# A change to a kernel

A Trainium2 kernel in raw Bass. Each change is traced through the code before it is run; then its result is given, and at the end why.

## The reference

~~~python
import numpy as np
import jax
import jax.numpy as jnp
def _softmax(x, axis=-1):
    return jax.nn.softmax(x, axis=axis)
def _gelu(x):
    return jax.nn.gelu(x, approximate=True)
def _silu(x):
    return jax.nn.silu(x)
def _sigmoid(x):
    return jax.nn.sigmoid(x)
def _layernorm(x, axis=-1, eps=1e-5):
    m = jnp.mean(x, axis=axis, keepdims=True)
    v = jnp.var(x, axis=axis, keepdims=True)
    return (x - m) / jnp.sqrt(v + eps)
def _scatter_add(tgt, idx, src, axis=0):
    return tgt.at[idx].add(src)
def _segment_sum(src, seg, n):
    return jax.ops.segment_sum(src, seg, n)
kernel_name = 'mk_conv_seq_d1_conv_nchw512_bafcd7'
def setup_inputs(seed: int = 0):
    np.random.seed(seed)
    _w = jnp.asarray
    def _rec_inputs():
        import jax
        import jax.numpy as jnp
        _gk = jax.random.key(seed)
        x = -0.000125 + 0.9999 * jax.random.normal(jax.random.fold_in(_gk, 1), (16, 512, 64, 64), jnp.float32)
        return x
    x = _rec_inputs()
    def _L0_conv_setup():
        import jax, jax.numpy as jnp
        import numpy as np
        from jax import lax
        IN_DIM = 512
        MID = IN_DIM // 2
        HEADS = 8
        B, H, W = (16, 64, 64)
        BN_EPS = 1e-05
        NORM_EPS = 1e-12
        key = jax.random.key(seed)
        ks = jax.random.split(key, 16)
        r = lambda k, shape, s=0.02: jax.random.normal(k, shape, dtype=jnp.float32) * s
        return {'x': jax.random.normal(ks[0], (B, IN_DIM, H, W), dtype=jnp.float32), 'reduce_w': r(ks[1], (MID, IN_DIM)), 'reduce_b': jnp.zeros((MID,), jnp.float32), 'dw_w': r(ks[2], (MID, 1, 3, 3), 0.1), 'dw_b': jnp.zeros((MID,), jnp.float32), 'bn_gamma': jnp.ones((MID,), jnp.float32), 'bn_beta': jnp.zeros((MID,), jnp.float32), 'bn_mean': r(ks[3], (MID,), 0.1), 'bn_var': jnp.ones((MID,), jnp.float32), 'gate_w1': r(ks[4], (MID // 8, MID)), 'gate_b1': jnp.zeros((MID // 8,), jnp.float32), 'gate_w2': r(ks[5], (MID, MID // 8)), 'gate_b2': jnp.zeros((MID,), jnp.float32), 'temperature': jnp.ones((HEADS, 1, 1), jnp.float32), 'post_w': r(ks[6], (IN_DIM, 2 * MID)), 'post_b': jnp.zeros((IN_DIM,), jnp.float32)}
    _L0_conv_all = _L0_conv_setup()
    _L0_conv_in = {k: v for k, v in _L0_conv_all.items() if k in ('reduce_w', 'reduce_b', 'dw_w', 'dw_b', 'bn_gamma', 'bn_beta', 'bn_mean', 'bn_var', 'gate_w1', 'gate_b1', 'gate_w2', 'gate_b2', 'temperature', 'post_w', 'post_b', )}
    del _L0_conv_all
    return {
        "x": x,
        "L0_conv_reduce_w": _L0_conv_in["reduce_w"],
        "L0_conv_reduce_b": _L0_conv_in["reduce_b"],
        "L0_conv_dw_w": _L0_conv_in["dw_w"],
        "L0_conv_dw_b": _L0_conv_in["dw_b"],
        "L0_conv_bn_gamma": _L0_conv_in["bn_gamma"],
        "L0_conv_bn_beta": _L0_conv_in["bn_beta"],
        "L0_conv_bn_mean": _L0_conv_in["bn_mean"],
        "L0_conv_bn_var": _L0_conv_in["bn_var"],
        "L0_conv_gate_w1": _L0_conv_in["gate_w1"],
        "L0_conv_gate_b1": _L0_conv_in["gate_b1"],
        "L0_conv_gate_w2": _L0_conv_in["gate_w2"],
        "L0_conv_gate_b2": _L0_conv_in["gate_b2"],
        "L0_conv_temperature": _L0_conv_in["temperature"],
        "L0_conv_post_w": _L0_conv_in["post_w"],
        "L0_conv_post_b": _L0_conv_in["post_b"],
    }
def reference(x, L0_conv_reduce_w, L0_conv_reduce_b, L0_conv_dw_w, L0_conv_dw_b, L0_conv_bn_gamma, L0_conv_bn_beta, L0_conv_bn_mean, L0_conv_bn_var, L0_conv_gate_w1, L0_conv_gate_b1, L0_conv_gate_w2, L0_conv_gate_b2, L0_conv_temperature, L0_conv_post_w, L0_conv_post_b):
    import jax
    import jax.numpy as jnp
    def _L0_conv_ref(x, reduce_w, reduce_b, dw_w, dw_b, bn_gamma, bn_beta, bn_mean, bn_var, gate_w1, gate_b1, gate_w2, gate_b2, temperature, post_w, post_b):
        import jax, jax.numpy as jnp
        import numpy as np
        from jax import lax
        IN_DIM = 512
        MID = IN_DIM // 2
        HEADS = 8
        B, H, W = (16, 64, 64)
        BN_EPS = 1e-05
        NORM_EPS = 1e-12
        Bsz, C, Hh, Ww = x.shape
        xr = jnp.einsum('bchw,oc->bohw', x, reduce_w) + reduce_b[:, None, None]
        xr = lax.conv_general_dilated(xr, dw_w, (1, 1), 'SAME', feature_group_count=MID, dimension_numbers=('NCHW', 'OIHW', 'NCHW'))
        xr = xr + dw_b[:, None, None]
        inv = bn_gamma / jnp.sqrt(bn_var + BN_EPS)
        xr = (xr - bn_mean[:, None, None]) * inv[:, None, None] + bn_beta[:, None, None]
        xr = jax.nn.relu(xr)
        fft_feat = jnp.fft.fft2(xr, norm='ortho')
        HWn = Hh * Ww
        qkv = fft_feat.reshape(Bsz, HEADS, MID // HEADS, HWn)
        nrm = jnp.sqrt(jnp.sum(jnp.abs(qkv) ** 2, axis=-1, keepdims=True))
        qn = qkv / jnp.maximum(nrm, NORM_EPS)
        attn = jnp.einsum('bhcn,bhdn->bhcd', qn, qn)
        attn = attn * temperature
        attn = jax.nn.softmax(attn.real, axis=-1)
        out = jnp.einsum('bhcd,bhdn->bhcn', attn, qkv.real)
        out = out.reshape(Bsz, MID, Hh, Ww).astype(jnp.complex64)
        out = jnp.fft.ifft2(out, norm='ortho').real
        g = jnp.mean(xr, axis=(-2, -1))
        g = jax.nn.relu(g @ gate_w1.T + gate_b1)
        g = jax.nn.sigmoid(g @ gate_w2.T + gate_b2)
        gated = g[:, :, None, None] * xr
        fwm = jnp.fft.ifft2(fft_feat * jnp.fft.fft2(gated)).real
        fused = jnp.concatenate([out, fwm], axis=1)
        y = jnp.einsum('bchw,oc->bohw', fused, post_w) + post_b[:, None, None] + x
        return y
    def _gn(v, G=32, eps=1e-5):
        B_, C_, H_, W_ = v.shape
        g = v.reshape(B_, G, C_ // G, H_, W_)
        m = jnp.mean(g, axis=(2, 3, 4), keepdims=True)
        s = jnp.var(g, axis=(2, 3, 4), keepdims=True)
        return ((g - m) / jnp.sqrt(s + eps)).reshape(v.shape)
    def _ln_c(v, eps=1e-6):
        m = jnp.mean(v, axis=1, keepdims=True)
        s = jnp.var(v, axis=1, keepdims=True)
        return (v - m) / jnp.sqrt(s + eps)
    def _ln_t(v, eps=1e-5):
        m = jnp.mean(v, axis=-1, keepdims=True)
        s = jnp.var(v, axis=-1, keepdims=True)
        return (v - m) / jnp.sqrt(s + eps)
    def _to_tokens(v):
        B_, C_, H_, W_ = v.shape
        return v.reshape(B_, C_, H_ * W_).transpose(0, 2, 1)
    def _from_tokens(t, like):
        B_, C_, H_, W_ = like.shape
        return t.transpose(0, 2, 1).reshape(B_, C_, H_, W_)
    x = _L0_conv_ref(x, L0_conv_reduce_w, L0_conv_reduce_b, L0_conv_dw_w, L0_conv_dw_b, L0_conv_bn_gamma, L0_conv_bn_beta, L0_conv_bn_mean, L0_conv_bn_var, L0_conv_gate_w1, L0_conv_gate_b1, L0_conv_gate_w2, L0_conv_gate_b2, L0_conv_temperature, L0_conv_post_w, L0_conv_post_b)
    return x
_drawn_inputs = setup_inputs
def setup_inputs(seed=0):
    import zlib
    import numpy as np
    out = dict(_drawn_inputs(seed))
    spreads = {'L0_conv_reduce_b': (0.0, 0.1),
     'L0_conv_dw_b': (0.0, 0.1),
     'L0_conv_bn_gamma': (1.0, 0.2),
     'L0_conv_bn_beta': (0.0, 0.1),
     'L0_conv_bn_var': (1.0, 0.2),
     'L0_conv_gate_b1': (0.0, 0.8),
     'L0_conv_gate_b2': (0.0, 0.481),
     'L0_conv_temperature': (1.0, 0.6),
     'L0_conv_post_b': (0.0, 0.1)}
    factors = {'L0_conv_reduce_w': 6.675, 'L0_conv_gate_w1': 8.0, 'L0_conv_gate_w2': 8.0}
    for name, (base, spread) in spreads.items():
        noise = np.random.default_rng([zlib.crc32(name.encode()), seed]).standard_normal(out[name].shape)
        drawn = base * np.exp(spread * noise) if base else spread * noise
        out[name] = jnp.asarray(drawn.astype(out[name].dtype))
    for name, factor in factors.items():
        out[name] = (out[name] * factor).astype(out[name].dtype)
    return out
~~~

## The kernel

This version passes the check below. Parts that the changes do not touch are left out, as marked.

~~~python
from contextlib import ExitStack
import numpy as np
import concourse.bass as bass
from concourse import mybir
F32 = mybir.dt.float32
F32R = mybir.dt.float32r
ALU = mybir.AluOpType
ACT = mybir.ActivationFunctionType
AX_X = mybir.AxisListType.X
P = 128
S = 64
CH = 512
NCH = S * S // CH
BN_EPS = 1e-5
NORM_EPS = 1e-12
TAPS = [0, 1, 2, 3, 5, 6, 7, 8]
CONV_ROWS = 16
NCONV = S // CONV_ROWS
CONV_OPS = len(TAPS) * 2
CONV_EARLY = 16
CONV_PER_POST = [4, 3]
TSLOTS = 4
PSLOTS = 3
def fourier_matrices():
# ... lines 25 to 38 left out
    d2s = lane.reshape(P, P)
    d3 = np.block([[c, s], [-s, c]])
    back = np.stack([2 * c[:32, :], -2 * s[:32, :]], axis=1)
    back[0, 0, :], back[0, 1, :] = 1 / 8, alt
    unlane = np.zeros((2, S, 2, S))
    for r in range(2):
        unlane[0, 32 * r:32 * r + 32, r, :] = back[:, 0, :]
        unlane[1, 32 * r:32 * r + 32, r, :] = back[:, 1, :]
    d3s = unlane.reshape(P, P)
    d4 = np.einsum("krw,ab->krabw", back, eye2).reshape(P, P)
    return np.stack([d1, d2, d2s, d3, d3s, d4], axis=1).astype(np.float32)
D1, D2, D2S, D3, D3S, D4 = range(6)
def conv_before(p):
    return min(CONV_EARLY + sum(CONV_PER_POST[n % 2] for n in range(p)), CONV_OPS * NCONV)
def unit_order(with_next):
    order = [("CS", 0), ("T1", 0), ("R1", 0)]
    next_chunk = 0
    def reduce_next():
        nonlocal next_chunk
        if with_next:
            order.append(("A", next_chunk))
        next_chunk += 1
    for i in range(1, 8):
        order.append(("T1", i))
        order.append(("D1", i - 1))
        if i % 4 < 3:
            order.append(("R1", i))
        if i in (2, 4, 6):
            reduce_next()
    order += [("D1", 7)]
    for j in range(8 + 3):
        if j < 8:
            order.append(("T2", j))
        if 1 <= j < 9:
            order.append(("D2", j - 1))
        if 2 <= j < 10:
            order.append(("T3", j - 2))
        if 3 <= j:
            order.append(("D3", j - 3))
        if j in (1, 3, 6, 8):
            reduce_next()
    order += [("W", 0), ("T4", 0), ("T4", 1)]
    reduce_next()
    order += [("D4", 0)]
    for i in range(8):
        if 1 <= i < 7:
            order.append(("T4", i + 1))
        order.append(("P0", i))
        if i + 1 < 8:
            order.append(("D4", i + 1))
        order.append(("P1", i))
    assert next_chunk == NCH
    return order
def build(nc, x, reduce_wt, dw, channel, bias_out, gate_w1t, gate_b1, gate_w2t, post_wt, fourier, identity, out):
    B = x.shape[0]
    KT = x.shape[1] // P
    CT = reduce_wt.shape[2] // P
    HG = gate_w1t.shape[2]
    order, order_last = unit_order(True), unit_order(False)
    PRE = NCH
    PER = len(order)
    assert PER % PSLOTS == 0
    place = {u: n for n, u in enumerate(order)}
    place_last = {u: n for n, u in enumerate(order_last)}
    transposed = {u: n for n, u in enumerate([u for u in order if u[0] in ("T1", "R1", "T2", "T3", "T4")])}
    used_by = {"T1": "D1", "R1": "D1", "T2": "D2", "T3": "D3", "T4": "D4"}
    made = list(transposed)
    for n, u in enumerate(made):
        if n >= TSLOTS:
            v = made[n - TSLOTS]
            for pl in (place, place_last):
                assert pl[(used_by[v[0]], v[1])] < pl[u]
    with ExitStack() as ctx:
        def sb(name, shape, dt=F32):
            return ctx.enter_context(nc.sbuf_tensor(name, shape, dt))
        def psum(name, shape):
            return ctx.enter_context(nc.psum_tensor(name, shape, F32))
        def sem(name):
            return ctx.enter_context(nc.semaphore(name))
        padded = sb("padded", [P, CT, S + 2, S + 2])
        xr = sb("xr", [P, CT, S + 1, S])
        EW = (S // 2 + 1) * S + 2
        eh = sb("eh", [P, CT, EW], F32R)
        el = sb("el", [P, CT, EW], F32R)
        Y = sb("Y", [P, CT, S, S])
        wrh = sb("wrh", [P, KT, CT * P], F32R)
        wrl = sb("wrl", [P, KT, CT * P], F32R)
        pw1 = sb("pw1", [P, CT, KT * P])
        pwh = sb("pwh", [P, CT, KT * P], F32R)
        pwl = sb("pwl", [P, CT, KT * P], F32R)
        wah = sb("wah", [P, CT, KT * P], F32R)
        wal = sb("wal", [P, CT, KT * P], F32R)
# ... lines 131 to 133 left out
        tt = sb("tt", [P, TSLOTS, 1024])
        fxh = sb("fxh", [P, 2 * CT, CH], F32R)
        fxl = sb("fxl", [P, 2 * CT, CH], F32R)
        packed = sb("packed", [P, 2, 2])
        Z = sb("Z", [P, 8, 3, S])
        xs = sb("xs", [P, 2, KT, CH])
        edge = sb("edge", [P, CT, S // 2])
        z0 = sb("z0", [P, KT, S // 2])
# ... lines 142 to 175 left out
        pw_raw = tt[:, 1].rearrange("p (t n) -> p t n", t=CT)
        pslot = psum("pslot", [P, PSLOTS, 1024])
        pgram = psum("pgram", [P, 512])
        psmall = psum("psmall", [P, 512])
# ... lines 180 to 216 left out
        def position(u, b, last):
            return PRE + (place_last if last else place)[u] + PER * b
        def slot(u, last):
            return (PRE + (place_last if last else place)[u]) % PSLOTS
        def wait_filled(eng, u, b, last=False):
            eng.wait_ge(filled, position(u, b, last) + 1)
        def wait_emptied(eng, u, b, last=False):
            n = PRE + (place_last if last else place)[u]
            eng.wait_ge(emptied[n % PSLOTS], n // PSLOTS + 1 + (PER // PSLOTS) * b)
        block = ctx.enter_context(nc.Block())
        def conv_view(ct, j, tap):
            dy, dx = tap // 3, tap % 3
            r = CONV_ROWS * j + dy
            return padded[:, ct, r:r + CONV_ROWS, dx:dx + S]
        def conv_out(ct, j):
            return xr[:, ct, CONV_ROWS * j:CONV_ROWS * (j + 1), 0:S]
        SMALL_STEPS = {}
        SMALL_NAMES = ["tot", "tsq", "nmaxed", "rn", "rnt", "rdiag0", "rdiag", "edge0", "edge1", "gplus", "gate",
                       "scores", "nmax", "rsum", "attn"]
        SMALL_WEIGHTS = [1, 1, 1, 1, 1, 1, 1, 1, 1, 1, 1, 19, 1, 1, 8]
        at = 0
# ... lines 238 to 240 left out
        SMALL_PER = at
        def small_at(name, b):
            return SMALL_STEPS[name] + SMALL_PER * b
        E_PER = 2 * 3 * CT
        MIRRORED_PER = 5 * CT
        def mirrored_at(i):
            return MIRRORED_PER // CT * (i // 4) + (2, 3, 5)[i % 4]
        XS_PER = 16 * (NCH // 2)
        RES_PER = 32 * (NCH // 2)
        @block.sync
        def _(sp):
            for dst, src in ((wr_raw, reduce_wt), (dw_sb[:], dw), (cv[:], channel), (po_b[:], bias_out),
                             (g1_sb[:], gate_w1t), (g2_sb[:], gate_w2t), (gb1[:], gate_b1),
                             (pw1[:], post_wt[:, 0:CT]), (pw_raw, post_wt[:, CT:2 * CT]),
                             (dft[:], fourier), (ident[:], identity)):
                sp.dma_start(dst, src).then_inc(consts_in, 16)
            def pixels(t, b, start, n):
                return t[b].rearrange("(t p) h w -> p t (h w)", p=P)[:, :, start:start + n]
            def load_x(b, k):
                sp.dma_start(xs[:, k % 2], pixels(x, b, CH * k, CH)).then_inc(xs_full[k % 2], 16)
            HALF = CH // 2
            LOWER = S * S // 2
            def rows(t, b, k, half, a):
                return pixels(t, b, HALF * k + LOWER * a, HALF)[:, 2 * half:2 * half + 2]
            def summed(k, half, a):
                return xs[:, k % 2, 2 * half:2 * half + 2, HALF * a:HALF * (a + 1)]
            def load_res(b, k, half):
                for a in range(2):
                    sp.dma_start(summed(k, half, a), rows(x, b, k, half, a)).then_inc(res_full[half][k % 2], 16)
# ... lines 270 to 273 left out
            def batch(b, last, more):
                if not last:
                    for k in range(2, NCH):
                        sp.wait_ge(x_low, k - 1 + NCH * (b + 1))
                        load_x(b + 1, k)
                    for k in range(2):
                        sp.wait_ge(x_low, NCH - 1 + k + NCH * (b + 1))
                        for half in range(2):
                            load_res(b, k, half)
                for k in range(NCH):
                    for half in range(2):
                        wait_emptied(sp, (f"P{half}", k), b, last)
                        for a in range(2):
                            sp.dma_start(rows(out, b, k, half, a),
                                         summed(k, half, a)).then_inc(stored[half][k % 2], 16)
                        n = 2 * k + half - 1
                        if n >= 0 and n // 2 + 2 < NCH:
                            kb, hb = n // 2, n % 2
                            sp.wait_ge(stored[hb][kb % 2], 32 * (kb // 2 + 1) + RES_PER * b)
                            load_res(b, kb + 2, hb)
                for k in range(2):
                    for half in range(2):
                        sp.wait_ge(stored[half][k], RES_PER * (b + 1))
                    if more:
                        load_x(b + 2, k)
# ... lines 299 to 301 left out
            with sp.Fori(0, B - 2) as b:
                batch(b, False, True)
            batch(B - 2, False, False)
            for k in range(2):
                for half in range(2):
                    load_res(B - 1, k, half)
            batch(B - 1, True, False)
        @block.gpsimd
        def _(pool):
            nc.gpsimd.memset(padded[:, :, 0:S + 2:S + 1, :], 0.0).then_inc(cleared, 1)
            nc.gpsimd.memset(padded[:, :, 1:S + 1, 0:S + 2:S + 1], 0.0).then_inc(cleared, 1)
            nc.gpsimd.memset(attn[:], 0.0).then_inc(cleared, 1)
            nc.gpsimd.memset(ones[:], 1.0).then_inc(cleared, 1)
        @block.tensor
        def _(pe):
            pe.wait_ge(consts_in, 16 * 11)
            pe.wait_ge(cleared, 4)
            def split_product(dst, w, v, first=True, last=True):
                for n, (a, c) in enumerate(((0, 0), (0, 1), (1, 0))):
                    mm = nc.tensor.matmul(dst, w[a], v[c], start=first and n == 0, stop=last and n == 2,
                                          skip_group_check=True)
                return mm
            def reduce_chunk(k, slot_k, x_count):
                pe.wait_ge(x_low, x_count)
                for m in range(CT):
                    for t in range(KT):
                        cols = slice(P * m, P * (m + 1))
                        mm = split_product(pslot[:, slot_k, CH * m:CH * (m + 1)], (wrh[:, t, cols], wrl[:, t, cols]),
                                           (fxh[:, t, :], fxl[:, t, :]), t == 0, t == KT - 1)
                mm.then_inc(filled, 1)
            pe.wait_ge(prep_act, 3)
            pe.wait_ge(prep_dve, 6)
            for k in range(NCH):
                if k >= PSLOTS:
                    pe.wait_ge(emptied[k % PSLOTS], k // PSLOTS)
                reduce_chunk(k, k % PSLOTS, k + 1)
            def rows_of(image, ct, row, n):
                return image[:, ct].rearrange("p h w -> p (h w)")[:, S * row:S * (row + n)]
            def batch(b, last):
                pl = place_last if last else place
                def begin(u, *sources):
                    n = PRE + pl[u]
                    need = {n % PSLOTS: n // PSLOTS}
                    for v in sources:
                        m = PRE + pl[v]
                        need[m % PSLOTS] = max(need.get(m % PSLOTS, 0), m // PSLOTS + 1)
                    for k in sorted(need):
                        pe.wait_ge(emptied[k], need[k] + (PER // PSLOTS) * b)
                    return n % PSLOTS
                def transposes(u, part, tiles=8, sources=()):
                    k = begin(u, *sources)
                    for n in range(tiles):
                        t = nc.tensor.transpose(pslot[:, k, P * n:P * (n + 1)], part(n), ident[:])
                    t.then_inc(filled, 1)
                def transform(u, source, matrix, more=None):
                    ts = transposed[source] % TSLOTS
                    k = begin(u, source)
                    for n in range(8):
                        dst, m = pslot[:, k, P * n:P * (n + 1)], dft[:, matrix(n), :]
                        if u[0] == "D4":
                            dst = pslot[:, k, CH * (n // 4):CH * (n // 4 + 1)].rearrange(
                                "p (a g w) -> p a g w", a=2, g=4)[:, :, n % 4, :]
                            m = m.rearrange("p (a w) -> p a w", a=2)
                        mm = nc.tensor.matmul(dst, tt[:, ts, P * n:P * (n + 1)], m, start=(n % 4 == 0), stop=True,
                                              skip_group_check=True)
                    if more is not None:
                        mm = more(mm)
                    mm.then_inc(filled, 1)
                for u in (order_last if last else order):
                    kind, i = u
                    ct, q = i // 4, i % 4
                    if kind == "A":
                        reduce_chunk(i, begin(u), i + 1 + NCH * (b + 1))
                    elif kind == "CS":
                        pe.wait_ge(small, small_at("tot", b))
                        for t in range(CT):
                            mm = nc.tensor.matmul(psmall[0:HG, 0:1], g1_sb[:, t, :], tot[:, t:t + 1],
                                                  start=(t == 0), stop=(t == CT - 1))
                        mm.then_inc(gate_mm, 1)
                        pe.wait_ge(small, small_at("rdiag", b))
                        k = begin(u)
                        mm = nc.tensor.matmul(pslot[:, k, 0:CT * P], ones[:], rdiag[:].rearrange("p a b -> p (a b)"),
                                              start=True, stop=True)
                        mm.then_inc(filled, 1)
                    elif kind == "T1":
                        if i == 0:
                            pe.wait_ge(relu_done, NCONV * CT * (b + 1))
                        transposes(u, lambda n: rows_of(xr, ct, 16 * q + 2 * n, 2))
                    elif kind == "R1":
                        pe.wait_ge(e_sum, 2 * (3 * ct + q + 1) + E_PER * b)
                        transposes(u, lambda n: tt[:, transposed[u] % TSLOTS, P * n:P * (n + 1)], 8 if q < 2 else 1)
                    elif kind == "D1":
                        def gram(mm):
                            if q < 3:
                                pe.wait_ge(mirrored, mirrored_at(i) + MIRRORED_PER * b)
                                ta, tb = transposed[("T1", i)] % TSLOTS, transposed[("R1", i)] % TSLOTS
                                rows = slice(0, P if q < 2 else S)
                                for n in range(8 if q < 2 else 1):
                                    mm = nc.tensor.matmul(pgram[:, P * ct:P * (ct + 1)], tt[rows, ta, P * n:P * (n + 1)],
                                                          tt[rows, tb, P * n:P * (n + 1)], start=(i == 0 and n == 0),
                                                          stop=(q == 2), skip_group_check=True)
                            return mm
                        transform(u, ("T1", i), lambda n: D1, gram)
                    elif kind == "T2":
                        transposes(u, lambda n: rows_of(Y, ct, 16 * q + 2 * n, 2), sources=[("D1", 4 * ct + 3)])
                        if i == 1:
                            pe.wait_ge(hid_ready, b + 1)
                            for t in range(CT):
                                mm = nc.tensor.matmul(psmall[:, 1 + t:2 + t], g2_sb[:, P * t:P * (t + 1)], hid[:],
                                                      start=True, stop=True)
                            mm.then_inc(gate_mm, 1)
                    elif kind == "D2":
                        transform(u, ("T2", i), lambda n: D2S if q == 0 and n == 0 else D2)
                    elif kind == "T3":
                        if q == 0:
                            pe.wait_ge(z_re, ct + 1 + CT * b)
                        pe.wait_ge(z_done, i + 1 + 8 * b)
                        transposes(u, lambda n: Z[:, n, 1:3].rearrange("p r k -> p (r k)"))
                    elif kind == "D3":
                        transform(u, ("T3", i), lambda n: D3S if q == 0 and n == 0 else D3)
                    elif kind == "W":
                        pe.wait_ge(small, small_at("attn", b))
                        k = begin(u)
                        for t in range(CT):
                            mm = nc.tensor.matmul(pslot[:, k, 512 * t:512 * t + KT * P], attn[:, t, :],
                                                  pw1[:, t, :], start=True, stop=True)
                        mm.then_inc(filled, 1)
                    elif kind == "T4":
                        transposes(u, lambda n: Y[:, n // 4].rearrange("p k h -> p (k h)")[:, 4 * i + n % 4::32],
                                   sources=[("D3", 7)])
                    elif kind == "D4":
                        transform(u, ("T4", i), lambda n: D4)
                    else:
                        half = int(kind[1])
                        if i == 0 and half == 0:
                            wait_emptied(pe, ("W", 0), b, last)
                            pe.wait_ge(edge_ready, b + 1)
                            for o in range(KT):
                                for t in range(CT):
                                    for w in (wah, wal):
                                        mm = nc.tensor.matmul(psmall[:, 128 + 32 * o:160 + 32 * o],
                                                              w[:, t, P * o:P * (o + 1)].bitcast(F32), edge[:, t, :],
                                                              start=(t == 0 and w is wah), stop=(t == 1 and w is wal))
                            mm.then_inc(edge_mm, 1)
                            pe.wait_ge(e_low, 3 * CT * (b + 1))
                        k = begin(u, ("D4", i), ("W", 0))
                        for m in range(2):
                            o = 2 * half + m
                            dst = pslot[:, k, CH * m:CH * (m + 1)]
                            cols = slice(P * o, P * (o + 1))
                            for t in range(CT):
                                split_product(dst, (pwh[:, t, cols], pwl[:, t, cols]),
                                              (fxh[:, CT * (i % 2) + t, :], fxl[:, CT * (i % 2) + t, :]),
                                              first=(t == 0), last=False)
                            for t in range(CT):
                                w = (wah[:, t, cols], wal[:, t, cols])
                                split_product(dst[:, 0:CH // 2], w, [part[:, t, 4 * S * i:4 * S * (i + 1)] for part in (eh, el)],
                                              first=False, last=(t == CT - 1))
                                top = S * (S // 2 - 4 * i) + S
                                v = [part[:, t, top:top - CH // 2:-1] for part in (eh, el)]
                                mm = split_product(dst[:, CH // 2:CH], w, v, first=False, last=(t == CT - 1))
                        mm.then_inc(filled, 1)
            with pe.Fori(0, B - 1) as b:
                batch(b, False)
            batch(B - 1, True)
        @block.scalar
        def _(act):
            act.wait_ge(consts_in, 16 * 11)
            act.wait_ge(prep_dve, 1)
            nc.scalar.activation(t_b[:], t_a[:], ACT.Sqrt).then_inc(prep_act, 1)
            nc.scalar.activation(wrh[:], wr_raw, ACT.Copy).then_inc(prep_act, 1)
            nc.scalar.activation(pwh[:], pw_raw, ACT.Copy).then_inc(prep_act, 1)
            act.wait_ge(cleared, 4)
            def split_high(k, full_count, count):
                if count:
                    act.wait_ge(filled, count)
                act.wait_ge(xs_full[k % 2], full_count)
                nc.scalar.activation(fxh[:], xs[:, k % 2], ACT.Copy).then_inc(x_high, 1)
            def pad_chunk(k, slot_k):
                for m in range(CT):
                    a = nc.scalar.activation(
                        padded[:, m, 1 + 8 * k:9 + 8 * k, 1:S + 1],
                        pslot[:, slot_k, CH * m:CH * (m + 1)].rearrange("p (h w) -> p h w", w=S),
                        ACT.Identity, bias=cv[:, REDUCE_B, m:m + 1])
                a.then_inc(emptied[slot_k], 1)
            def centre(j):
                for t in range(CT):
                    nc.scalar.activation(conv_out(t, j), conv_view(t, j, 4), ACT.Copy,
                                         scale=dw_sb[:, t, 4:5]).then_inc(centred, 1)
            def relu(j, base):
                act.wait_ge(tapped, CONV_OPS * (j + 1) + base)
                for t in range(CT):
                    nc.scalar.activation(conv_out(t, j), conv_out(t, j), ACT.Relu, scale=bn_s[:, t:t + 1],
                                         bias=bn_b[:, t:t + 1], accum_out=sums[:, t, j:j + 1]).then_inc(relu_done, 1)
            def squares(j, base):
                act.wait_ge(relu_done, CT * (j + 1) + base)
                for t in range(CT):
                    for half in range(2):
                        n = 2 * (CT * j + t) + half
                        if not (isinstance(base, int) and base + n == 0):
                            act.wait_ge(stats, n + 2 * base)
                        r = CONV_ROWS * j + 8 * half
                        nc.scalar.activation(pgram[:].rearrange("p (h w) -> p h w", w=S), xr[:, t, r:r + 8, :],
                                             ACT.Square, accum_out=ssq[:, t, 2 * j + half:2 * j + half + 1]).then_inc(stats, 1)
            for k in range(NCH):
                split_high(k, 16 * (k // 2 + 1), k)
                act.wait_ge(filled, k + 1)
                pad_chunk(k, k % PSLOTS)
                act.wait_ge(emptied[k % PSLOTS], k // PSLOTS + 1)
                if k % 2 == 1:
                    centre(k // 2)
            act.wait_ge(prep_dve, 4)
            for j in range(NCONV):
                relu(j, 0)
                squares(j, 0)
            def batch(b, last):
                wait = lambda u: wait_filled(act, u, b, last)
                done_taps = CONV_OPS * NCONV * (b + 1)
                done_relu = NCONV * CT * (b + 1)
                relu_at = [next(p for p in range(2 * NCH) if conv_before(p) >= CONV_OPS * (j + 1))
                           for j in range(NCONV)]
                def copy_tile(u):
                    k = slot(u, last)
                    nc.scalar.activation(tt[:, transposed[u] % TSLOTS, :], pslot[:, k, :],
                                         ACT.Copy).then_inc(emptied[k], 1)
                def split_next(k):
                    if not last and k < NCH:
                        position_before = position(("A", k - 1), b, last) + 1 if k else None
                        if k:
                            act.wait_ge(filled, position_before)
                        act.wait_ge(xs_full[k % 2], 16 * (k // 2 + 1) + XS_PER * (b + 1))
                        nc.scalar.activation(fxh[:], xs[:, k % 2], ACT.Copy).then_inc(x_high, 1)
                for u in (order_last if last else order):
                    kind, i = u
                    ct, q = i // 4, i % 4
                    if kind in ("CS", "T3", "R1"):
                        if kind == "R1":
                            at, n = (1024 * q, 1024) if q < 2 else (2048, S + 2)
                            blk = 3 * ct + q
                            act.wait_ge(e_sum, 2 * (blk + 1) + E_PER * b)
                            nc.scalar.activation(eh[:, ct, at:at + n], tt[:, transposed[u] % TSLOTS, 0:n],
                                                 ACT.Copy).then_inc(e_high, 1)
                            if i == 1:
                                split_next(0)
                        if kind == "CS":
                            act.wait_ge(small, small_at("tsq", b))
                            nc.scalar.activation(nrm[:], tsq[:], ACT.Sqrt).then_inc(nrm_ready, 1)
                            act.wait_ge(gate_mm, 1 + 2 * b)
                            nc.scalar.activation(hid[:], psmall[0:HG, 0:1], ACT.Relu, bias=gb1[:],
                                                 scale=1.0 / (S * S)).then_inc(hid_ready, 1)
                        continue
                    if kind in ("P0", "P1"):
                        p = 2 * i + int(kind[1])
                        if p == 0:
                            act.wait_ge(edge_mm, b + 1)
                            nc.scalar.activation(z0[:].rearrange("p a b -> p (a b)"), psmall[:, 128:256],
                                                 ACT.Copy).then_inc(edge_out, 1)
                        for j in range(NCONV):
                            if not last and p == relu_at[j]:
                                relu(j, done_taps)
                                squares(j, done_relu)
                        continue
                    wait(u)
                    k = slot(u, last)
                    if kind in ("T1", "T2", "T4"):
                        copy_tile(u)
                    elif kind == "A":
                        pad_chunk(i, k)
                        split_next(i + 1)
                        if i in (3, 4, 6, 7):
                            wait_emptied(act, ("A", i), b)
                            if i == 3:
                                wait_emptied(act, ("A", 2), b)
                                centre(0)
                            elif i == 4:
                                centre(1)
                            elif i == 6:
                                wait_emptied(act, ("A", 5), b)
                                wait_emptied(act, ("A", 4), b)
                                centre(2)
                            else:
                                centre(3)
                    elif kind == "D1":
                        dst = Y[:, ct, :, 16 * q:16 * q + 16].rearrange("p k (n a) -> p k n a", a=2)
                        src = pslot[:, k, :].rearrange("p (n k a) -> p k n a", n=8, a=2)
                        nc.scalar.activation(dst, src, ACT.Copy).then_inc(emptied[k], 1)
                    elif kind == "D2":
                        v = pslot[:, k, :].rearrange("p (n r k) -> p n r k", n=8, r=2)
                        if i >= 1:
                            wait(("T3", i - 1))
                        nc.scalar.activation(Z[:, :, 0:2, :], v, ACT.Copy).then_inc(emptied[k], 1)
                        wait_emptied(act, u, b, last)
                        if q == 0:
                            nc.scalar.activation(packed[:], Z[:, 0, 0:2, 0:S:32], ACT.Square).then_inc(packed_sq, 1)
                            act.wait_ge(packed_sq, ct + 1 + CT * b)
                        act.wait_ge(z_im, i + 1 + 8 * b)
                        nc.scalar.activation(Z[:, :, 0:2, :], Z[:, :, 0:2, :], ACT.Square).then_inc(sq_ready, 1)
                        if i == 1:
                            act.wait_ge(gate_mm, 2 + 2 * b)
                            for t in range(CT):
                                a = nc.scalar.activation(gexp[:, t:t + 1], psmall[:, 1 + t:2 + t], ACT.Exp,
                                                         scale=-1.0, bias=ng_b2[:, t:t + 1])
                            a.then_inc(gexp_ready, 1)
                        if i == 3:
                            act.wait_ge(small, small_at("nmax", b))
                            for t in range(CT):
                                a = nc.scalar.activation(expd[:, t, :], scores[:, t, :], ACT.Exp,
                                                         bias=nmax[:, t:t + 1], accum_out=esum[:, t:t + 1])
                                a.then_inc(exp_ready, 1)
                    elif kind == "D3":
                        dst = Y[:, ct, 16 * q:16 * q + 16, :].rearrange("p k h -> p (k h)")
                        nc.scalar.activation(dst, pslot[:, k, :], ACT.Copy).then_inc(emptied[k], 1)
                    elif kind == "W":
                        nc.scalar.activation(wah[:].rearrange("p a b -> p (a b)"), pslot[:, k, :], ACT.Copy,
                                             scale=0.5).then_inc(w_high, 1)
                    elif kind == "D4":
                        if i == 0:
                            act.wait_ge(small, small_at("gate", b))
                        for t in range(CT):
                            a = nc.scalar.activation(
                                fxh[:, CT * (i % 2) + t, :], pslot[:, k, CH * t:CH * (t + 1)],
                                ACT.Copy, scale=gate[:, t:t + 1])
                        a.then_inc(f_high, 1)
            with act.Fori(0, B - 1) as b:
                batch(b, False)
            batch(B - 1, True)
        @block.vector
        def _(dve):
# ... lines 630 to 642 left out
            nc.vector.tensor_tensor(wrl[:], wr_raw, wrh[:].bitcast(F32), ALU.subtract).then_inc(prep_dve, 1)
            nc.vector.tensor_tensor(pwl[:], pw_raw, pwh[:].bitcast(F32), ALU.subtract).then_inc(prep_dve, 1)
            def split_low(k, count):
                dve.wait_ge(x_high, count)
                nc.vector.tensor_tensor(fxl[:], xs[:, k % 2], fxh[:].bitcast(F32), ALU.subtract).then_inc(x_low, 1)
            def conv_step(n, base, centre_base, chunks=None):
                j, tap, t = n // CONV_OPS, TAPS[n % CONV_OPS // CT], n % CT
                if n % CONV_OPS == 0:
                    dve.wait_ge(centred, CT * (j + 1) + centre_base)
                    if chunks is not None:
                        c = min(2 * j + 2, NCH - 1)
                        dve.wait_ge(emptied[c % PSLOTS], c // PSLOTS + 1)
                if n >= CT:
                    dve.wait_ge(tapped, n - CT + 1 + base)
                nc.vector.scalar_tensor_tensor(out=conv_out(t, j), in0=conv_view(t, j, tap),
                                               scalar=dw_sb[:, t, tap:tap + 1], in1=conv_out(t, j),
                                               op0=ALU.mult, op1=ALU.add).then_inc(tapped, 1)
# ... lines 660 to 665 left out
            def batch(b, last):
# ... lines 667 to 671 left out
                def step(ins, name=None, wait_for=True):
                    count[0] += 1
                    ins.then_inc(small, 1)
                    if name is not None:
                        assert SMALL_STEPS[name] == count[0], (name, count[0])
                    if wait_for:
                        dve.wait_ge(small, count[0] + SMALL_PER * b)
                def e_block(blk, b):
# ... lines 680 to 684 left out
                    t, r = blk // 3, 16 * (blk % 3)
                    n = 16 if r < 32 else 2
                    dst = tt[:, transposed[u] % TSLOTS, 0:S * n].rearrange("p (h w) -> p h w", w=S)
                    top = S - r
                    nc.vector.tensor_tensor(dst[:, :, 1:S], xr[:, t, r:r + n, 1:S],
                                            xr[:, t, top:top - n:-1, S - 1:0:-1], ALU.add).then_inc(e_sum, 1)
                    nc.vector.tensor_tensor(dst[:, :, 0], xr[:, t, r:r + n, 0],
                                            xr[:, t, top:top - n:-1, 0], ALU.add).then_inc(e_sum, 1)
                def conv_early(n):
                    if last:
                        return
                    for _ in range(n):
                        if early[0] < CONV_EARLY:
                            conv_step(early[0], conv_base, centre_base)
                            early[0] += 1
                for u in (order_last if last else order):
                    kind, i = u
                    ct, q = i // 4, i % 4
                    k = slot(u, last)
                    if kind == "A":
                        if i + 1 < NCH:
                            wait(u)
                            split_low(i + 1, i + 2 + NCH * (b + 1))
                    elif kind == "CS":
                        dve.wait_ge(stats, 2 * NCONV * CT * (b + 1))
                        step(nc.vector.tensor_reduce(tot[:], sums[:], AX_X, ALU.add), "tot")
# ... lines 711 to 721 left out
                        nc.vector.tensor_copy(cscale[:].rearrange("p a b -> p (a b)"),
                                              pslot[:, k, 0:CT * P]).then_inc(emptied[k], 1)
                    elif kind == "R1":
                        blk = 3 * ct + q
                        at, n = (1024 * q, 1024) if q < 2 else (2048, S + 2)
                        ta, tb = transposed[("T1", i)] % TSLOTS, transposed[u] % TSLOTS
                        dve.wait_ge(e_high, blk + 1 + 3 * CT * b)
# ... lines 729 to 732 left out
                        wait_emptied(dve, ("T1", i), b, last)
                        rows, cols = (slice(0, P), slice(0, 1024)) if q < 2 else (slice(0, S), slice(0, P))
                        nc.vector.tensor_tensor(tt[rows, tb, cols], pslot[rows, k, cols], tt[rows, ta, cols],
                                                ALU.subtract).then_inc(mirrored, 1)
# ... lines 737 to 754 left out
                    elif kind == "D2":
# ... lines 756 to 788 left out
                        if i == 4:
                            dve.wait_ge(exp_ready, 2 * (b + 1))
                            step(nc.vector.reciprocal(rsum[:], esum[:]), "rsum")
                            for t in range(CT):
                                for g in range(4):
                                    rows = slice(32 * g, 32 * g + 32)
                                    step(nc.vector.tensor_scalar(attn[rows, t, 32 * g:32 * g + 32], expd[rows, t, :],
                                                                 rsum[rows, t:t + 1], None, ALU.mult), wait_for=False)
                    elif kind == "T3":
                        wait(u)
                        nc.vector.tensor_copy(tt[:, transposed[u] % TSLOTS, :], pslot[:, k, :]).then_inc(emptied[k], 1)
                        conv_early(2 if i == 7 else 1)
                    elif kind == "W":
# ... lines 802 to 841 left out
_VECTORS = ["reduce_b", "dw_b", "bn_gamma", "bn_beta", "bn_mean", "bn_var", "gate_b2"]
def kernel(**inputs):
# ... lines 844 to 847 left out
    def tiles(v):
        return v.reshape(-1, P).T
    def weight(w):
        return w.T.reshape(-1, P, w.shape[0]).transpose(1, 0, 2)
# ... lines 852 to 867 left out
    for name, v in layout.items():
        v = np.ascontiguousarray(v)
        arrays[f"in_{name}"] = v
        args[name] = nc.dram_tensor(f"in_{name}", v.shape, mybir.dt.from_np(v.dtype), kind="ExternalInput").ap()
    out = nc.dram_tensor("out_y", a["x"].shape, F32, kind="ExternalOutput").ap()
# ... lines 873 to 876 left out
~~~

## The check

Each version is built for the chip and then run in the instruction-level simulator with its race detector on. The run must end, and the outputs must be finite and agree with the reference within bounds. A version can fail by a data race, a semaphore race, a deadlock, NaN or inf, wrong values, a read of memory that it has not written, or a refusal by the build. The simulator fills memory that was never written with NaN and refuses most reads of bytes that still belong to an earlier tile.

## Change 1, to the kernel above

~~~diff
--- before.py
+++ after.py
@@ -444,22 +444,23 @@
                                                               start=(t == 0 and w is wah), stop=(t == 1 and w is wal))
                             mm.then_inc(edge_mm, 1)
                             pe.wait_ge(e_low, 3 * CT * (b + 1))
-                        k = begin(u, ("D4", i), ("W", 0))
-                        for m in range(2):
-                            o = 2 * half + m
-                            dst = pslot[:, k, CH * m:CH * (m + 1)]
-                            cols = slice(P * o, P * (o + 1))
-                            for t in range(CT):
-                                split_product(dst, (pwh[:, t, cols], pwl[:, t, cols]),
-                                              (fxh[:, CT * (i % 2) + t, :], fxl[:, CT * (i % 2) + t, :]),
-                                              first=(t == 0), last=False)
+                        k = begin(u, ("W", 0))
+                        banks = [(pslot[:, k, CH * m:CH * (m + 1)], slice(P * (2 * half + m), P * (2 * half + m + 1)))
+                                 for m in range(2)]
+                        for dst, cols in banks:
                             for t in range(CT):
                                 w = (wah[:, t, cols], wal[:, t, cols])
                                 split_product(dst[:, 0:CH // 2], w, [part[:, t, 4 * S * i:4 * S * (i + 1)] for part in (eh, el)],
-                                              first=False, last=(t == CT - 1))
+                                              first=(t == 0), last=False)
                                 top = S * (S // 2 - 4 * i) + S
                                 v = [part[:, t, top:top - CH // 2:-1] for part in (eh, el)]
-                                mm = split_product(dst[:, CH // 2:CH], w, v, first=False, last=(t == CT - 1))
+                                split_product(dst[:, CH // 2:CH], w, v, first=(t == 0), last=False)
+                        wait_emptied(pe, ("D4", i), b, last)
+                        for dst, cols in banks:
+                            for t in range(CT):
+                                mm = split_product(dst, (pwh[:, t, cols], pwl[:, t, cols]),
+                                                   (fxh[:, CT * (i % 2) + t, :], fxl[:, CT * (i % 2) + t, :]),
+                                                   first=False, last=(t == CT - 1))
                         mm.then_inc(filled, 1)
             with pe.Fori(0, B - 1) as b:
                 batch(b, False)
@@ -556,6 +557,9 @@
                             act.wait_ge(edge_mm, b + 1)
                             nc.scalar.activation(z0[:].rearrange("p a b -> p (a b)"), psmall[:, 128:256],
                                                  ACT.Copy).then_inc(edge_out, 1)
+                            if not last:
+                                wait_emptied(act, ("A", 7), b)
+                                centre(3)
                         for j in range(NCONV):
                             if not last and p == relu_at[j]:
                                 relu(j, done_taps)
@@ -568,19 +572,17 @@
                     elif kind == "A":
                         pad_chunk(i, k)
                         split_next(i + 1)
-                        if i in (3, 4, 6, 7):
+                        if i in (3, 4, 6):
                             wait_emptied(act, ("A", i), b)
                             if i == 3:
                                 wait_emptied(act, ("A", 2), b)
                                 centre(0)
                             elif i == 4:
                                 centre(1)
-                            elif i == 6:
+                            else:
                                 wait_emptied(act, ("A", 5), b)
                                 wait_emptied(act, ("A", 4), b)
                                 centre(2)
-                            else:
-                                centre(3)
                     elif kind == "D1":
                         dst = Y[:, ct, :, 16 * q:16 * q + 16].rearrange("p k (n a) -> p k n a", a=2)
                         src = pslot[:, k, :].rearrange("p (n k a) -> p k n a", n=8, a=2)
~~~

### Trace

1. The diff, hunk by hunk.
   - PE, `P0`/`P1`: `begin(u, ("D4", i), ("W", 0))` loses `("D4", i)`. The `wah`/`wal` × `eh`/`el` products now come first, for both `m`, with `first=(t == 0)` on `dst[:, 0:CH // 2]` and again on `dst[:, CH // 2:CH]`. Then `wait_emptied(pe, ("D4", i), b, last)`, then the `pwh`/`pwl` × `fxh`/`fxl` products with `first=False`. PSUM touched: `pslot`, two banks per unit.
   - ACT, `P0` with p == 0: adds `wait_emptied(act, ("A", 7), b)` and `centre(3)` when not `last`. Touches `xr` rows 48..63, `padded` and `centred`.
   - ACT, `A`: `i == 7` drops out of the list, and with it its `wait_emptied` and `centre(3)`; the `elif i == 6` becomes `else`.

2. Is the moved D4 wait still ahead of every read of `fxh`/`fxl`? The early loop reads only `wah`, `wal`, `eh` and `el`. The second loop is the first to read `fxh[:, CT * (i % 2) + t, :]` and `fxl`, and `wait_emptied(pe, ("D4", i), b, last)` stands directly before it. `wait_emptied` waits for `n // PSLOTS + 1 + (PER // PSLOTS) * b` on `emptied[n % PSLOTS]`. `begin` formed `m // PSLOTS + 1` plus the same batch term, so the value is identical. The D4 branch that fills `fxl` is left out, but the condition relied on has not changed.

3. Are the early operands ready? `e_low` is awaited at i == 0, half == 0 with `3 * CT * (b + 1)`, on the same PE queue before any P product, and this covers later units too. `wah`/`wal` are covered by `("W", 0)`, still a source of `begin`. The mirrored slice at i = 0 starts at `top = 64 * 32 + 64 = 2112` and runs down to 1857. At i = 7 it starts at 64 * 4 + 64 = 320 and ends at 65. `EW` is 33 * 64 + 2 = 2114, so both are in range, and the expression is unaltered. `edge_mm` and its `psmall` products are untouched.

4. Is the slot free before the first write? `begin` still puts `need[n % PSLOTS] = n // PSLOTS`, so the previous tenant has been emptied. For `P0` with i = 0 the order is A7, D4 0, P0 0, which gives three different slots. The early products therefore write other banks than the ones ACT reads for D4 0. No bank conflict arises from starting earlier.

5. Does PE wait on something that depends on itself? `P0 i` waits for D4 i, which PE issued earlier and which ACT and DVE empty. ACT handles D4 0 before P0 0. Only work queued after those waits is delayed, so there is no cycle.

6. Moved `centre(3)`: which waits went with the old place? At i == 7 there was only `wait_emptied(act, ("A", 7), b)`, and it moved along. `conv_view(t, 3, 4)` reads padded rows 49..64, written by chunks 6 (rows 49..56) and 7 (rows 57..64). Chunk 6 is awaited by `wait_emptied(act, ("A", i), b)` at i == 6, earlier on ACT. Both writers are covered. Overwriting `xr` later than before cannot collide with the T1 or e_block reads that come earlier in the order.

7. Can the later `centre(3)` starve DVE? `conv_step` with n = 48 waits for `CT * 4 + centre_base`. `conv_before(p)` runs 16, 20, 23, 27, 30, 34, 37, 41, 44, 48, so stripe 3 is not started until p = 9 is reached. ACT issues `centre(3)` at p = 0. Before that it waits for `edge_mm`, which PE raises before the P0 0 products and which needs no stripe-3 tap. `relu_at[0]` is 0, so `relu(0, ...)` comes after `centre(3)` and needs only 16 taps, which are stripe 0. The order of increments on `centred` stays 0, 1, 2, 3. No deadlock here, and the last batch skips it with `if not last`.

8. Now the start flags. Is one bank opened twice? `dst = pslot[:, k, CH * m:CH * (m + 1)]` is 512 fp32, 2 KiB, exactly one bank over 128 partitions. The halves `dst[:, 0:256]` and `dst[:, 256:512]` share that bank and all four quadrants. `split_product` passes `start=first and n == 0`. By hand for `P0`, i = 0, m = 0:
   - t = 0, lower half: start=True clears the bits of the whole bank and writes columns 0..255, setting their bits. Two more products add.
   - t = 0, upper half: `first=(t == 0)` is True again, so start=True clears the bits of the whole bank, those of columns 0..255 included, then writes 256..511 and sets their bits. Two more add there.
   - t = 1, lower half: start=False, but the bits of 0..255 are clear, so the (0, 0) product overwrites. The t = 0 partial sum is lost. The (0, 1) and (1, 0) products add.
   - t = 1, upper half: bits are set, so it adds correctly.
   - `pw` products: start=False over all 512 columns with all bits set, so they add.

9. Does the clear really reach the whole bank? The Trainium skill's PSUM page says a `first_mm` matmul clears the bits, not the data, over the 2 KiB bank in the quadrants written, and that two groups open at once in the same bank and quadrant cannot both use it; the first is overwritten with no error raised. The passing code depends on the same thing: `transform` uses `start=(n % 4 == 0)`, so columns 128..511 are overwritten only because the n = 0 start cleared their bits. The earlier P code opened the bank once, with the full-width `pw` product. `skip_group_check=True` is already passed by `split_product`, so no group check is asked for.

10. How far do the values move? Columns 0..255 of each bank are pixels 256i..256i + 255, and over i = 0..7 these make up rows 0..31 of the image. There, every output channel of every batch, the last included, loses the t = 0 half of the attention term: 128 of 256 channels, through `post_w` entries of about 0.02. With averaged channel values near a half, that is roughly 0.02 * sqrt(128) * 0.5, about 0.1 or more per pixel, on outputs of order one to two. The kernel spends three products per matmul on precision, so an error of some percent over half of the image should exceed the bounds, although the bounds are not printed. The values stay finite: the lost partial is replaced, not mixed with unwritten data.

11. Weighing. The moved waits and the moved `centre(3)` close by steps 2 to 7, with no race or hang found. The double start in one bank is certain on every schedule, since PE issues these matmuls in order, and it loses a real term silently. The forecast is a run that ends and returns finite outputs that are wrong in the upper half of each image. The remaining doubt is only whether the bounds are loose enough to hide it.

Verdict before the run: it gives wrong values (chance of passing: 4 in 100).

### Result

The version gave wrong values.

~~~text
output 0 (16, 512, 64, 64): relative error 2.244e-02 (under 2e-2 is asked for); farthest at (2, 207, 28, 24): 2.0688300132751465 for 2.4498143196105957
~~~

## Trying a fix

Step 8 found this fault. The farthest element, (2, 207, 28, 24), is in image row 28, inside rows 0..31 of step 10, and 2.244e-02 is a finite, moderate error. A repair must open each bank once, so `first=(t == 0)` on `dst[:, CH // 2:CH]` has to go.

~~~diff
--- before.py
+++ after.py
@@ -455,5 +455,5 @@
                                 top = S * (S // 2 - 4 * i) + S
                                 v = [part[:, t, top:top - CH // 2:-1] for part in (eh, el)]
-                                split_product(dst[:, CH // 2:CH], w, v, first=(t == 0), last=False)
+                                split_product(dst[:, CH // 2:CH], w, v, first=False, last=False)
                         wait_emptied(pe, ("D4", i), b, last)
                         for dst, cols in banks:
~~~

The lower half's start at t = 0 clears the bits of the whole bank. The upper half's first product then overwrites columns 256..511, and every later product adds on both halves. No wait, count or operand changes, and the failing run met no race or hang. What remains is a numeric fault hidden under the first one, such as a slip in the moved `centre(3)`, which steps 6 and 7 make unlikely. Chance of passing: 96 in 100.

The patched version passed the check.

The run confirms that `first=False` on `dst[:, CH // 2:CH]` cures the fault: each bank of a `P0` or `P1` unit now gets one start, from the lower half at t = 0. Nothing of change 1 is given up, and no wait or order is added. The early products, the later wait for `D4` and the moved `centre(3)` passed only together, so neither hunk is proven alone. The patched version was not run on a chip.

## Why change 1 failed

The rule is from the PSUM page of the Trainium skill: a starting matmul clears the written-bits, not the data, of the whole 2 KiB bank in its quadrants, and a later matmul without start overwrites where the bit is clear. Before change 1 the full-width `pwh`/`pwl` product at t = 0 opened each bank once, and both halves only added to it. A chip would be harmed too: that page reports this overwrite as measured on trn2, with no error raised.

The trace in hindsight. The forecast was right. Step 8 decided it, and step 9 tied it to the bank-wide clear. Recounted, the `conv_before` values of step 7 and the ranges of the mirrored slice in step 3 hold. The size in step 10 was an estimate; the result settles that the bounds catch the error, though narrowly. Steps 2 and 6 lean in part on the left-out D4 and `e_block` lines of the vector engine. The failing run reported no race or hang and the patched version passed, which agrees with steps 2 to 7.

To carry over. When a reorder makes several partial-width matmuls the first writers of a PSUM bank in place of one full-width matmul, check that the first one issued in that bank and quadrant carries the start flag, and that no further start is issued there while another part's sum still has products to come. Such a start makes that sum's next product overwrite it, with no error on a chip, nor in the simulator where `skip_group_check=True` is passed, as here. A second start is harmless to a part to which nothing more is added.
